# A change to a kernel

A Trainium2 kernel in raw Bass. Each change is traced through the code before it is run; then its result is given, and at the end why.

## The inputs

The reference program's inputs, by name, type and shape:

~~~text
x: float32 [128, 128, 2048]
itok_B_0_15: int32 [128]
itok_B_8_3872: int32 [128]
L0_cond_weights: float32 [16, 128, 128]
L1_cond_log_dt: float32 [128]
L1_cond_C: float32 [128, 64, 2]
L1_cond_log_A_real: float32 [128, 64]
L1_cond_A_imag: float32 [128, 64]
L1_cond_D: float32 [128]
~~~

## The kernel

This version passes the check below. Parts that the changes do not touch are left out, as marked.

~~~python
import concourse.bass as bass
from concourse import mybir
from contextlib import ExitStack
B, H, T = 128, 128, 2048
P = 128
N = 64
NCOND = 16
CHUNK = 256
NSEG = 2
SEG = T // NSEG
NCH = SEG // CHUNK
NBLK = SEG // P
BANK = 512
NQ = SEG // BANK
SLOTS = 4
GROUPS = H // SLOTS
AHEAD = 4
ROWS_FIRST = B + AHEAD
SETUP = 2, 4, 19, 20, 28, 29
ROW_GROUPS = (B - AHEAD) // SLOTS
PAD = 1024
PIECE = 256
COPIES = 16
KROW = P + CHUNK
KCOPIES = COPIES * KROW // P
ROUND = 12582912.0
LOG2E = 1.4426950408889634
LN2 = (0.693359375, -2.12194440e-4)
TWO_PI = (6.28125, 1.9350051879882812e-3, 3.019915981956752e-7)
INV_2PI = 0.15915494309189535
SIN_SCALE = 6.283185
EXP_POLY = [1 / 5040, 1 / 720, 1 / 120, 1 / 24, 1 / 6, 0.5, 1.0, 1.0]
HIGH, LOW = 17, 16
NEXP = HIGH + LOW
NTRIG = 2 * NEXP
COL_P1, COL_P2, COL_Q1, COL_Q2 = 0, HIGH, 2 * HIGH, 2 * HIGH + LOW
COL_M, COL_R, COL_DP = NTRIG, NTRIG + 2, NTRIG + 4
NCOL = NTRIG + 6
HS = 16
C_EYE, C_SWAP, C_ONES, C_TAU, C_OFF, C_EXP, C_DELTA = 0, 128, 256, 384, 384 + NTRIG, 384 + 2 * NTRIG, 384 + 2 * NTRIG + NEXP
NCONST = C_DELTA + CHUNK
def s4d_program(nc, x, cond, length, weights, log_dt, c_in, log_a_real, a_imag, d_in, const_in, out):
    fp32, fp32r, int32, uint8 = mybir.dt.float32, mybir.dt.float32r, mybir.dt.int32, mybir.dt.uint8
    ALU = mybir.AluOpType
    ACT = mybir.ActivationFunctionType
    x1_dram = [nc.dram_tensor(f"x1_scratch{i}", (B, H * SEG + PAD), fp32, kind="Internal").ap() for i in range(NSEG)]
    k_dram = nc.dram_tensor("k_scratch", (H, 3, KCOPIES, P), fp32, kind="Internal").ap()
    b_dram = nc.dram_tensor("b_scratch", (H, P, 4 * P), fp32, kind="Internal").ap()
    edge_dram = nc.dram_tensor("edge_scratch", (H, P, B), fp32, kind="Internal").ap()
    ctx = ExitStack()
    with ctx:
        def sb(name, shape, dt=fp32):
            return ctx.enter_context(nc.sbuf_tensor(name, shape, dt))
        def sem(name):
            return ctx.enter_context(nc.semaphore(name))
        views = ExitStack()
        tile_r = [views.enter_context(nc.sbuf_tensor(f"tile_r{i}", [P, SEG], fp32r)) for i in range(SLOTS)]
        k_cols_r = views.enter_context(nc.sbuf_tensor("k_cols_r", [P, P], fp32r))
        views.close()
        decay = sb("decay", [P, H, NEXP])
# ... lines 61 to 81 left out
        par = [sb(f"par{i}", [P, NCOL]) for i in range(SLOTS)]
# ... lines 83 to 86 left out
        halves = sb("halves", [P, N])
        m_mat = [sb(f"m_mat{i}", [P, P + 1]) for i in range(2)]
        r_mat = [sb(f"r_mat{i}", [P, P]) for i in range(SLOTS)]
# ... lines 90 to 101 left out
        def early(name, shape):
            return set_up.enter_context(nc.sbuf_tensor(name, shape, fp32))
# ... lines 104 to 123 left out
        bank = [ctx.enter_context(nc.psum_tensor(f"bank{i}", [P, BANK], fp32)) for i in range(8)]
# ... lines 125 to 153 left out
        x2_stored = [sem(f"x2_stored{i}") for i in range(SLOTS)]
        par_ready = sem("par_ready")
        e_ready = sem("e_ready")
        mats_ready = sem("mats_ready")
        gen_made = sem("gen_made")
        b_half = sem("b_half")
        b_stored = [sem(f"b_stored{i}") for i in range(SLOTS)]
        b_loaded = [sem(f"b_loaded{i}") for i in range(SLOTS)]
        b_ready = sem("b_ready")
        e_half = sem("e_half")
        e_split = sem("e_split")
        k_kept = sem("k_kept")
        k_turned = sem("k_turned")
# ... lines 167 to 183 left out
        def exp_steps(eng, link, dst, work, work_i):
            v, k, r, p = work
            link(eng.tensor_scalar(v, v, -87.0, 88.0, ALU.max, ALU.min))
            link(eng.tensor_scalar(k, v, LOG2E, ROUND, ALU.mult, ALU.add))
            link(eng.tensor_scalar(k, k, -ROUND, None, ALU.add))
            link(eng.tensor_scalar(r, k, -LN2[0], None, ALU.mult))
            link(eng.tensor_tensor(r, r, v, ALU.add))
            link(eng.tensor_scalar(v, k, -LN2[1], None, ALU.mult))
            link(eng.tensor_tensor(r, r, v, ALU.add))
            link(eng.tensor_scalar(work_i, k, 127.0, float(2 ** 23), ALU.add, ALU.mult))
            link(eng.tensor_scalar(p, r, EXP_POLY[0], EXP_POLY[1], ALU.mult, ALU.add))
            for c in EXP_POLY[2:]:
                link(eng.tensor_tensor(p, p, r, ALU.mult))
                link(eng.tensor_scalar(p, p, c, None, ALU.add))
            link(eng.tensor_tensor(dst, p, work_i.bitcast(fp32), ALU.mult))
        def row_groups(eng, group, *setup):
            group(0)
            for first, last, share in zip((1,) + SETUP, SETUP + (GROUPS,), setup + (None,)):
                with eng.Fori(first, last) as g:
                    group(g)
                if share:
                    share()
            for g in range(GROUPS, ROWS_FIRST // SLOTS):
                group(g)
        def channel_groups(eng, group):
# ... lines 209 to 216 left out
            group(NSEG * GROUPS - 1, 1, False)
        def later(g, j, seg, d):
            k, gd = g * SLOTS + (j + d), g + (j + d) // SLOTS
            if isinstance(g, int):
                if k >= NSEG * H:
                    return None
                seg = k // H
            return seg, k, gd
        def states_before(seg, k):
            return k * NCH if seg == 0 else k * (NCH - 1) + H
        def splits_before(seg, k):
            return k * (NCH - 1) if seg == 0 else k * NCH - H
        def mats_before(seg, k):
            return k * 2 if seg == 0 else k + H
        def e_before(seg, k):
            return k * 3
        block = ctx.enter_context(nc.Block())
        NSETUP = 7
        @block.sync
        def _(sp):
# ... lines 237 to 245 left out
            def load_row(n, j, seg, b):
                if not (isinstance(n, int) and n < SLOTS):
                    sp.wait_ge(row_made, n * NQ - (SLOTS - 1) * NQ)
                sp.dma_start(row_x[j][:, :], x[bass.ds(b, 1), :, seg * SEG:(seg + 1) * SEG].rearrange("a c t -> (a c) t")).then_inc(x_loaded[j], 16)
            def rows(g, seg):
                for j in range(SLOTS):
                    n = g * SLOTS + j
                    load_row(n, j, seg, n if seg == 0 else n - B)
            def load_x1(seg, k, j, gd):
                if isinstance(k, int) and k % H == 0:
                    for i in range(SLOTS):
                        sp.wait_ge(x1_stored[i], 16 * (B // SLOTS) * (seg + 1))
                if not (isinstance(k, int) and k < SLOTS):
                    sp.wait_ge(x2_stored[j], gd * 16 * NQ if seg == 0 else gd * 16 + 16 * GROUPS)
                sp.dma_start(tile[j], x1_dram[seg][:, bass.ds(k * SEG - seg * H * SEG, SEG)]).then_inc(x1_loaded[j], 16)
            def store_kernel(k, j):
                i = j % 2
                sp.wait_ge(k_ready, k + 1)
                sp.dma_start(k_dram[bass.ds(k, 1), :, :, :].rearrange("a n s w -> (a s) n w"), k_rows[i][:, :, :]).then_inc(k_stored[i], 16)
            def load_toeplitz(seg, k, j, gd):
                if seg == 0:
                    sp.wait_ge(k_stored[j % 2], gd * 32 + (j // 2 + 1) * 16)
                else:
                    sp.wait_ge(y_made, k * NQ - 3 * NQ)
                row = k_dram[bass.ds(k - seg * H, 1), 0:1, 0:1, 0:1]
                for n, dst, first in ((1, t_hi[j][:, :].bitcast(fp32), 0), (2, t_lo[j][:, :].bitcast(fp32), 0), (0, toep[j][:, :], P)):
                    skewed = bass.AP(row.tensor, row.offset + (n * KCOPIES * P + first), [[KROW + P // COPIES, COPIES], [1, P // COPIES], [1, CHUNK - first]])
                    sp.dma_start(dst, skewed).then_inc(toep_loaded[j], 16)
            def store_x2_half(k, j, q):
                sp.wait_ge(y_taken, k * NQ + (q + 1))
                sp.dma_start(out[:, bass.ds(k, 1), q * BANK:(q + 1) * BANK].rearrange("b a t -> b (a t)"), tile[j][:, q * BANK:(q + 1) * BANK]).then_inc(x2_stored[j], 16)
            def load_edge(k, j):
                i = j % 2
                if isinstance(k, int) and k < H + 2:
                    sp.wait_ge(edge_saved[i], 16 * (H // 2))
                else:
                    sp.wait_ge(s_split, k * NCH - (2 * NCH + H - 1))
                    sp.wait_ge(s_made, k * (NCH - 1) + (H + 1 - 2 * (NCH - 1)))
                sp.dma_start(edge[i][:, :], edge_dram[bass.ds(k - H, 1), :, :].rearrange("a n b -> (a n) b")).then_inc(edge_loaded[i], 16)
            def load_b(k, j):
                if isinstance(k, int) and k < H + SLOTS:
                    sp.wait_ge(b_stored[j], 16 * GROUPS)
                sp.wait_ge(y_made, k * NQ - 3 * NQ)
                sp.dma_start(b_mat[j][:, :, :, :].bitcast(fp32).rearrange("s h a n -> s (h a n)"), b_dram[bass.ds(k - H, 1), :, :].rearrange("a s n -> (a s) n")).then_inc(b_loaded[j], 16)
            rows(0, 0)
            with sp.Fori(1, SETUP[-1] + 1) as g:
                rows(g, 0)
            store_kernel(0, 0)
            with sp.Fori(SETUP[-1] + 1, GROUPS) as g:
                rows(g, 0)
            for g in range(GROUPS, ROWS_FIRST // SLOTS):
                rows(g, 1)
            load_toeplitz(0, 0, 0, 0)
            sp.wait_ge(par_ready, 1)
            load_x1(0, 0, 0, 0)
            store_kernel(1, 1)
            load_x1(0, 1, 1, 0)
            for n in range(ROWS_FIRST, ROWS_FIRST + 3):
                load_row(n, n % SLOTS, 1, n - B)
            def interleaved(g, with_rows):
                for j in range(SLOTS):
                    k = g * SLOTS + j
                    after, then, third = (later(g, j, 0, d) for d in (1, 2, 3))
                    j1, j2, j3 = ((j + d) % SLOTS for d in (1, 2, 3))
                    load_x1(then[0], k + 2, j2, then[2])
                    if after[0] == 0:
                        load_toeplitz(0, k + 1, j1, after[2])
                    if then[0] == 1:
                        load_toeplitz(1, k + 2, j2, then[2])
                    if then[0] == 0:
                        store_kernel(k + 2, j2)
                    if not (isinstance(k, int) and k == 0):
                        store_x2_half(k - 1, j3, 1)
                    if with_rows and not (isinstance(g, int) and k + 3 >= B - AHEAD):
                        load_row(k + ROWS_FIRST + 3, j3, 1, k + AHEAD + 3)
                    if third[0] == 1:
                        load_b(k + 3, j3)
                    store_x2_half(k, j, 0)
                    sp.wait_ge(s_ready, states_before(0, k) + NCH)
# ... lines 325 to 327 left out
                if isinstance(g, int) and g == GROUPS - 1:
                    store_x2_half(k, j, 1)
                    load_x1(1, k + 3, j3, third[2])
                    sp.wait_ge(b_stored[j], 16 * GROUPS)
            def last_segment(g):
                for j in range(SLOTS):
# ... lines 334 to 346 left out
        def _(pool):
            done = [0]
            def link(ins):
                done[0] += 1
                ins.then_inc(pool_step, 1)
                pool.wait_ge(pool_step, done[0])
# ... lines 353 to 356 left out
            def bc(ap, k):
                return ap.unsqueeze(2).to_broadcast([P, HS, k])
# ... lines 359 to 382 left out
            def make_e(seg, k, j):
                if not (isinstance(k, int) and k < SLOTS):
                    pool.wait_ge(gen_made, k - 1 if seg == 0 else H)
                    pool.wait_ge(k_kept, k - 3 if seg == 0 else H)
                    pool.wait_ge(e_split, k - 3)
                    pool.wait_ge(e_ready, e_before(seg, k))
                if seg == 0:
                    pool.tensor_copy(m_mat[j % 2][:, P:P + 1], ck_all[:, bass.ds(k, 1)])
                pool.tensor_copy(par[j][:, :], table[:, bass.ds(k - seg * H, 1), :].rearrange("p a k -> p (a k)")).then_inc(par_ready, 1)
                pool.wait_ge(par_ready, k + 1)
                for n, (p0, q0) in enumerate(((COL_P1, COL_Q1), (COL_P2, COL_Q2))):
                    pool.tensor_tensor(outer[:, n, :].rearrange("p (a b) -> p a b", b=LOW),
                                       par[j][:, p0:p0 + LOW].unsqueeze(2).to_broadcast([P, LOW, LOW]),
                                       par[j][:, q0:q0 + LOW].unsqueeze(1).to_broadcast([P, LOW, LOW]),
                                       ALU.mult).then_inc(e_ready, 1)
                pool.wait_ge(e_ready, e_before(seg, k) + 2)
                pool.tensor_tensor(e_mat[j][:, :], outer[:, 0, CHUNK - 1::-1], outer[:, 1, CHUNK - 1::-1], ALU.add).then_inc(e_ready, 1)
            for k in range(SLOTS):
                if k:
                    pool.wait_ge(e_ready, e_before(0, k))
                if k >= 2:
                    pool.wait_ge(gen_made, k - 1)
                make_e(0, k, k)
            pool.wait_ge(w_halved, 1)
            def store_b(k, j):
                pool.wait_ge(b_ready, k + 1)
                pool.dma_start(b_dram[bass.ds(k, 1), :, :].rearrange("a s n -> (a s) n"), b_mat[j][:, :, :, :].bitcast(fp32).rearrange("s h a n -> s (h a n)")).then_inc(b_stored[j], 16)
            def split_row(m, j):
                i, n = j % 2, m + ROWS_FIRST
                which = pool.value_load(cond_sb[0:1, bass.ds(n, 1)], min_val=0, max_val=NCOND - 1)
                pool.wait_ge(row_made, n * NQ - NQ)
                whole, half = (a[:, bass.ds(which, 1), :].rearrange("c k d -> c (k d)") for a in (w_all, w_all_hi))
                pool.tensor_copy(w_hi[i][:, :], half)
                pool.tensor_tensor(w_lo[i][:, :], whole, half.bitcast(fp32), ALU.subtract)
                pool.wait_ge(row_halved, m + 1)
                for at in range(0, SEG, PIECE):
                    cols = slice(at, at + PIECE)
                    last = pool.tensor_tensor(x_lo[i][:, cols], row_x[j][:, cols], x_hi[i][:, cols].bitcast(fp32), ALU.subtract)
                last.then_inc(row_split, 1)
            split_row(0, 0)
            for k in range(2):
                store_b(k, k)
            def channels(g, with_rows):
                for j in range(SLOTS):
                    store_b(g * SLOTS + (j - 2), (j + 2) % SLOTS)
                    make_e(0, g * SLOTS + j, j)
                    if with_rows or j < 3:
                        split_row(g * SLOTS + (j - 3), (j + 1) % SLOTS)
            with pool.Fori(1, ROW_GROUPS) as g:
                channels(g, True)
            for g in range(ROW_GROUPS, GROUPS):
                channels(g, False)
            for k in range(H - 2, H):
                store_b(k, k % SLOTS)
            with pool.Fori(GROUPS, NSEG * GROUPS) as g:
                for j in range(SLOTS):
                    make_e(1, g * SLOTS + j, j)
        @block.scalar
        def _(act):
            def base_sines():
                act.wait_ge(base_arg, 1)
                nc.scalar.activation(trig_out[:, :, :], trig_arg[:, :, :], ACT.Sin, scale=SIN_SCALE).then_inc(base_trig, 1)
            def pick_w(n, j):
                if isinstance(n, int) and n == 0:
                    act.wait_ge(w_ready, 1)
                if not (isinstance(n, int) and n < SLOTS):
                    act.wait_ge(row_made, n * NQ - (SLOTS - 1) * NQ)
                which = act.value_load(cond_sb[0:1, bass.ds(n, 1)], min_val=0, max_val=NCOND - 1)
                nc.scalar.activation(w_sel[j][:, :], w_all[:, bass.ds(which, 1), :].rearrange("c k d -> c (k d)"), ACT.Copy).then_inc(w_picked, 1)
            def halve_x(m, j, q):
                i, n, cols = j % 2, m + ROWS_FIRST, slice(q * BANK, (q + 1) * BANK)
                if q == 0:
                    act.wait_ge(row_made, n * NQ - NQ)
                    act.wait_ge(x_loaded[j], n * 4 + (16 - j * 4))
                ins = nc.scalar.activation(x_hi[i][:, cols], row_x[j][:, cols], ACT.Copy)
                if q == NQ - 1:
                    ins.then_inc(row_halved, 1)
            def take_row(n, j, q, from_bank):
                if q == 0 and not (isinstance(n, int) and n < SLOTS):
                    act.wait_ge(x1_stored[j], n * 4 - j * 4)
                act.wait_ge(row_made, n * NQ + (q + 1))
                nc.scalar.activation(row_y[j][:, q * BANK:(q + 1) * BANK], from_bank[:, :], ACT.Copy).then_inc(row_taken, 1)
            def store_row(n, j, seg, b):
                act.wait_ge(row_taken, n * NQ + NQ)
                act.dma_start(x1_dram[seg][bass.ds(b, 1), 0:H * SEG].rearrange("a (h t) -> (a h) t", t=SEG), row_y[j][:, :]).then_inc(x1_stored[j], 16)
            def rows(g):
                for j in range(SLOTS):
                    n = g * SLOTS + j
                    for q in range(NQ):
                        take_row(n, j, q, bank[(j % 2) * NQ + q])
                        if q == 0:
                            pick_w(n + 2, (j + 2) % SLOTS)
                    if isinstance(g, int) and g >= GROUPS:
                        store_row(n, j, 1, n - B)
                    else:
                        store_row(n, j, 0, n)
            def keep_parameters():
                act.wait_ge(turned_done, 5)
                for n, dst in enumerate((ar_t[:, :], f_t[:, :], table[:, :, COL_M], table[:, :, COL_M + 1])):
                    last = nc.scalar.activation(dst, bank[4][:, n * P:(n + 1) * P], ACT.Copy)
                last.then_inc(turned_kept, 1)
                nc.scalar.activation(ck_all[:, :], bank[5][:, 0:P], ACT.Copy).then_inc(turned_kept, 1)
            def make_sines(half):
                act.wait_ge(sin_arg, H // HS)
                part = table[:, half * (H // 2):(half + 1) * (H // 2), 0:NTRIG]
                nc.scalar.activation(part, part, ACT.Sin, scale=SIN_SCALE).then_inc(sin_done, 1)
            def keep_b(k, j):
                act.wait_ge(gen_made, k + 1)
                if not (isinstance(k, int) and k < SLOTS):
                    act.wait_ge(b_stored[j], k * 4 - j * 4)
                nc.scalar.activation(b_hi[j], b_part, ACT.Copy).then_inc(b_half, 1)
            def halve_e(seg, k, j):
                act.wait_ge(e_ready, e_before(seg, k) + 3)
                if not (isinstance(k, int) and k < SLOTS):
                    act.wait_ge(y_made, k * NQ - 3 * NQ)
                nc.scalar.activation(e_hi[j][:, :], e_mat[j][:, :], ACT.Copy).then_inc(e_half, 1)
            def first_matrices(k):
                for e in ((0, 1), (2,))[k]:
                    halve_e(0, e, e)
                keep_b(k, k)
            act.wait_ge(consts_in, 16 * (NSETUP + 1))
            act.wait_ge(w_in, 32)
            nc.scalar.activation(eye_r[:, :], eye, ACT.Copy).then_inc(eye_made, 1)
            pick_w(0, 0)
            pick_w(1, 1)
            row_groups(act, rows, base_sines, keep_parameters, lambda: make_sines(0), lambda: make_sines(1), lambda: first_matrices(0), lambda: first_matrices(1))
            def keep_u(k, j, q):
                act.wait_ge(u_made, k * NQ + (q + 1))
                blocks = t_bank[q][:, :].rearrange("s (k b) -> s k b", b=B)
                nc.scalar.activation(u_odd[j % 2][:, 2 * q:2 * q + 2, :], blocks[:, 1::2, :], ACT.Copy)
                nc.scalar.activation(u_hi[j % 2][:, 4 * q:4 * q + 4, :], blocks, ACT.Copy).then_inc(u_half, 1)
            def keep_s(seg, k, j, c):
                made = states_before(seg, k) + c
                act.wait_ge(s_made, made)
                if c == NCH and not (isinstance(k, int) and k < 2):
                    act.wait_ge(edge_saved[j % 2], k * 8 - j % 2 * 8)
                dst = edge[j % 2] if c == NCH else state[c]
                nc.scalar.activation(dst[:, :], s_bank[j % 2][:, (c - 1) * P:c * P], ACT.Copy).then_inc(s_ready, 1)
                if c < NCH:
                    act.wait_ge(s_ready, made)
                    nc.scalar.activation(s_hi[c][:, :], state[c][:, :], ACT.Copy).then_inc(s_half, 1)
            def store_x2(k, j):
                act.wait_ge(y_taken, k * NQ + NQ)
                act.dma_start(out[:, bass.ds(k - H, 1), SEG:2 * SEG].rearrange("b a t -> b (a t)"), tile[j]).then_inc(x2_stored[j], 16)
            def halve_edge(k, j, gd):
                act.wait_ge(edge_loaded[j % 2], gd * 32 + (j // 2 + 1) * 16 - 16 * H // 2)
                act.wait_ge(y_made, k * NQ)
                nc.scalar.activation(s_hi[0][:, :], edge[j % 2][:, :], ACT.Copy).then_inc(s_half, 1)
            keep_b(2, 2)
            for q in range(NQ):
                keep_u(0, 0, q)
            nc.scalar.activation(w_all_hi[:, :, :], w_all[:, :, :], ACT.Copy).then_inc(w_halved, 1)
            for q in range(NQ):
                halve_x(0, 0, q)
            def channels(g, seg, with_rows):
                for j in range(SLOTS):
                    k = g * SLOTS + j
                    j1, j3 = (j + 1) % SLOTS, (j + 3) % SLOTS
                    after, third = later(g, j, seg, 1), later(g, j, seg, 3)
                    next_row = with_rows and not (isinstance(g, int) and k + 1 >= B - AHEAD)
                    if seg == 1:
                        halve_edge(k, j, g)
                    if third and seg == 0:
                        halve_e(third[0], k + 3, j3)
                    if next_row:
                        for q in range(NQ):
                            halve_x(k + 1, j1, q)
                    keep_s(seg, k, j, 1)
                    if after:
                        keep_u(k + 1, j1, 0)
                    keep_s(seg, k, j, 2)
                    if after:
                        keep_u(k + 1, j1, 1)
                    keep_s(seg, k, j, 3)
                    if with_rows:
                        take_row(k + ROWS_FIRST, j, 0, row_bank)
                    if not (isinstance(k, int) and k == 0) and (with_rows or (seg == 0 and k == B - AHEAD)):
                        store_row(k + (ROWS_FIRST - 1), (j + 3) % SLOTS, 1, k + (AHEAD - 1))
                    if third and third[0] == 0:
                        keep_b(k + 3, j3)
                    if seg == 0:
                        keep_s(seg, k, j, NCH)
                    if with_rows:
                        take_row(k + ROWS_FIRST, j, 1, row_bank)
                    if seg == 1:
                        if third:
                            halve_e(1, k + 3, j3)
                        store_x2(k, j)
            channel_groups(act, channels)
        @block.vector
        def _(dve):
            done = [0]
            def link(ins):
                done[0] += 1
                ins.then_inc(dve_step, 1)
                dve.wait_ge(dve_step, done[0])
# ... lines 579 to 611 left out
            def complex_mult(o_re, o_im, a_re, a_im, b_re, b_im, conj=False):
                link(v.tensor_tensor(w0, a_re, b_re, ALU.mult))
                link(v.tensor_tensor(w1, a_im, b_im, ALU.mult))
                link(v.tensor_tensor(o_re, w0, w1, ALU.add if conj else ALU.subtract))
                link(v.tensor_tensor(w0, a_im, b_re, ALU.mult))
                link(v.tensor_tensor(w1, a_re, b_im, ALU.mult))
                link(v.tensor_tensor(o_im, w0, w1, ALU.subtract if conj else ALU.add))
# ... lines 619 to 625 left out
            for n, (one, two) in enumerate(((ar, ar), (trig_arg[:, 0, :], trig_arg[:, 0, :]), (lr, li), (li, lr), (c2r, c2i))):
# ... lines 627 to 631 left out
                else:
                    v.tensor_copy(turned[:, n, N:P], two).then_inc(base_done, 1)
            dve.wait_ge(steps_made, 1)
            link(v.tensor_scalar(mask[:, :], step_i, len_f[:, 0:1], None, ALU.is_lt))
            v.tensor_tensor(halves[:, :], eye[:, 0:N], swap[:, 0:N], ALU.add).then_inc(halves_made, 1)
            dve.wait_ge(turned_kept, 2)
            for q in range(H // HS):
                hs = slice(q * HS, (q + 1) * HS)
                link(v.tensor_tensor(ex[0][:, :].rearrange("p (h k) -> p h k", k=NEXP), ar_t[:, hs].unsqueeze(2).to_broadcast([P, HS, NEXP]),
                                     tau_exp.unsqueeze(1).to_broadcast([P, HS, NEXP]), ALU.mult))
                exp_steps(v, link, decay_cols[:, q * HS * NEXP:(q + 1) * HS * NEXP], [e[:, :] for e in ex[0:4]], ex_i[:, :])
            dve.sem_inc(decay_done, 1)
            def mats(seg, k, j):
                i, p = j % 2, par[j]
                dve.wait_ge(par_ready, k + 1)
                if seg == 0 and not (isinstance(k, int) and k < 2):
                    dve.wait_ge(gen_made, k - 1)
                if not (isinstance(k, int) and k < 4):
                    dve.wait_ge(y_made, k * NQ - 3 * NQ)
                def pairs(dst, col):
                    return v.tensor_tensor(dst.rearrange("p (a n) -> p a n", a=2), halves[:, :].unsqueeze(1).to_broadcast([P, 2, N]),
                                           p[:, col:col + 2].unsqueeze(2).to_broadcast([P, 2, N]), ALU.mult)
                pairs(r_mat[j][:, :], COL_R).then_inc(mats_ready, 1)
                if seg == 0:
                    pairs(m_mat[i][:, 0:P], COL_M).then_inc(mats_ready, 1)
            def keep_k(k, j):
                dve.wait_ge(b_half, k + 1)
                if isinstance(k, int) and k == 0:
                    dve.wait_ge(pad_zeroed, 1)
                else:
                    dve.wait_ge(k_turned, k)
                columns = k_cols[:, 0:KCOPIES].rearrange("p (s n) -> p s n", n=KROW // P)
                v.tensor_tensor(columns[:, :, 0:2], k_part.unsqueeze(1).to_broadcast([P, COPIES, 2]),
                                par[j][:, COL_DP:COL_DP + 2].unsqueeze(1).to_broadcast([P, COPIES, 2]), ALU.add).then_inc(k_kept, 1)
            def split_k(k, j):
                i, row = j % 2, k_rows[j % 2]
                dve.wait_ge(k_turned, k + 1)
                if not (isinstance(k, int) and k < 2):
                    dve.wait_ge(k_stored[i], k * 8 - i * 8)
                v.tensor_copy(row[:, 1, :].bitcast(fp32r), k_turn).then_inc(k_half, 1)
                v.tensor_copy(row[:, 0, :], k_turn)
                dve.wait_ge(k_half, k + 1)
                v.tensor_tensor(row[:, 2, :].bitcast(fp32r), k_turn, row[:, 1, :], ALU.subtract).then_inc(k_ready, 1)
            def split_b(k, j):
                dve.wait_ge(b_half, k + 1)
                v.tensor_tensor(b_lo[j], b_part, b_hi[j].bitcast(fp32), ALU.subtract).then_inc(b_ready, 1)
            def split_e(k, j):
                dve.wait_ge(e_half, k + 1)
                v.tensor_tensor(e_lo[j][:, :], e_mat[j][:, :], e_hi[j][:, :].bitcast(fp32), ALU.subtract).then_inc(e_split, 1)
            def split_u(k, j, q):
                dve.wait_ge(u_half, k * NQ + (q + 1))
                blocks = slice(4 * q, 4 * q + 4)
                v.tensor_tensor(u_lo[j % 2][:, blocks, :], t_bank[q][:, :].rearrange("s (k b) -> s k b", b=B),
                                u_hi[j % 2][:, blocks, :].bitcast(fp32), ALU.subtract).then_inc(u_ready, 1)
            def split_s(seg, k, j, c):
                dve.wait_ge(s_half, splits_before(seg, k) + (c + seg))
                whole = edge[j % 2] if c == 0 else state[c]
                v.tensor_tensor(s_lo[c][:, :], whole[:, :], s_hi[c][:, :].bitcast(fp32), ALU.subtract).then_inc(s_split, 1)
            def take_y(seg, k, j, q):
                dve.wait_ge(y_made, k * NQ + (q + 1))
                dve.sem_inc(y_seen, 1)
                cols = slice(q * BANK, (q + 1) * BANK)
                v.copy_predicated(tile[j][:, cols], mask[:, seg * SEG + q * BANK:seg * SEG + (q + 1) * BANK], y_bank[q][:, :]).then_inc(y_taken, 1)
            for k in range(2):
                mats(0, k, k)
                split_e(k, k)
            for k in range(3):
                keep_k(k, k)
                split_b(k, k)
                if k == 0:
                    mats(0, 2, 2)
                    split_e(2, 2)
                if k < 2:
                    split_k(k, k)
            for q in range(NQ):
                split_u(0, 0, q)
            def channels(g, seg, with_rows):
                for j in range(SLOTS):
                    k = g * SLOTS + j
                    j1, j3 = (j + 1) % SLOTS, (j + 3) % SLOTS
                    after, third = later(g, j, seg, 1), later(g, j, seg, 3)
                    then = later(g, j, seg, 2)
                    makes = third and third[0] == 0
                    if seg == 1:
                        split_s(seg, k, j, 0)
                    if third:
                        mats(third[0], k + 3, j3)
                    if third and seg == 0:
                        split_e(k + 3, j3)
                    split_s(seg, k, j, 1)
                    if then and then[0] == 0:
                        split_k(k + 2, (j + 2) % SLOTS)
                    if after:
                        split_u(k + 1, j1, 0)
                    split_s(seg, k, j, 2)
                    if after:
                        split_u(k + 1, j1, 1)
                    split_s(seg, k, j, 3)
                    take_y(seg, k, j, 0)
                    if makes:
                        keep_k(k + 3, j3)
                        split_b(k + 3, j3)
                    if third and seg == 1:
                        split_e(k + 3, j3)
                    take_y(seg, k, j, 1)
            channel_groups(dve, channels)
        @block.tensor
        def _(pe):
            mm = nc.tensor.matmul
            pe.wait_ge(w_in, 32)
            def turn_parameters():
                pe.wait_ge(base_done, 1)
                for n in range(5):
                    nc.tensor.transpose(bank[4 + n // 4][:, (n % 4) * P:(n % 4 + 1) * P], turned[:, n, :], eye).then_inc(turned_done, 1)
            def row_product(n, j, q, to_bank):
                if q == 0:
                    pe.wait_ge(x_loaded[j], n * 4 + (16 - j * 4))
                    pe.wait_ge(w_picked, n + 1)
                if not (isinstance(n, int) and n < 2):
                    pe.wait_ge(row_taken, n * NQ + (q + 1 - 2 * NQ))
                mm(to_bank[:, :], w_sel[j][:, :], row_x[j][:, q * BANK:(q + 1) * BANK], start=True, stop=True).then_inc(row_made, 1)
            def rows(g):
                for j in range(SLOTS):
                    for q in range(NQ):
                        row_product(g * SLOTS + j, j, q, bank[(j % 2) * NQ + q])
            def turn(k, j, q):
                if not (isinstance(k, int) and k == 0):
                    pe.wait_ge(u_ready, k * NQ + (q - 1))
                for n in range(4):
                    at = (4 * q + n) * P
                    ins = nc.tensor.transpose(t_bank[q][:, n * P:(n + 1) * P].bitcast(fp32r), tile_r[j][:, at:at + P], eye_r[:, :])
                ins.then_inc(u_made, 1)
            def make_mats(k, j):
                i = j % 2
                pe.wait_ge(e_ready, e_before(0, k) + 3)
                pe.wait_ge(mats_ready, mats_before(0, k) + 2)
                if not (isinstance(k, int) and k == 0):
                    pe.wait_ge(b_ready, k)
                    pe.wait_ge(k_ready, k)
                for p in range(2):
                    ins = mm(gen_part[:, p, :], e_mat[j][:, p * P:(p + 1) * P], m_mat[i][:, :], start=True, stop=True)
                ins.then_inc(gen_made, 1)
            def turn_k(k, j):
                pe.wait_ge(k_kept, k + 1)
                pe.wait_ge(b_ready, k + 1)
                nc.tensor.transpose(gen_bank[:, BANK - P:BANK].bitcast(fp32r), k_cols_r[:, :], eye_r[:, :]).then_inc(k_turned, 1)
            def split_mm(to, w_hi, w_lo, m_hi, m_lo, start, stop):
                mm(to, w_hi, m_hi, start=start, stop=False, skip_group_check=True)
                mm(to, w_hi, m_lo, start=False, stop=False, skip_group_check=True)
                return mm(to, w_lo, m_hi, start=False, stop=stop, skip_group_check=True)
            def row_in_parts(m, j, q):
                i, cols = j % 2, slice(q * BANK, (q + 1) * BANK)
                if q == 0:
                    pe.wait_ge(row_split, m + 1)
                pe.wait_ge(row_taken, m * NQ + (ROWS_FIRST * NQ + q))
                split_mm(row_bank[:, :], w_hi[i][:, :], w_lo[i][:, :], x_hi[i][:, cols], x_lo[i][:, cols], start=True, stop=True).then_inc(row_made, 1)
            def drive(seg, k, j):
                i, n = j % 2, NCH - seg
                if seg == 0:
                    pe.wait_ge(b_ready, k + 1)
                else:
                    pe.wait_ge(b_loaded[j], k * 4 + (16 - j * 4 - 4 * H))
                pe.wait_ge(u_ready, k * NQ + NQ)
                if not (isinstance(k, int) and k < 2):
                    pe.wait_ge(s_ready, states_before(seg, k - 1))
                u = [a[i][:, :, :].rearrange("s (c p) b -> s c p b", p=2)[:, 0:n, :, :] for a in (u_hi, u_lo)]
                for p in range(2):
                    ins = split_mm(s_bank[i][:, 0:n * P], b_hi[j][:, p, :], b_lo[j][:, p, :], u[0][:, :, p, :], u[1][:, :, p, :],
                                   start=(p == 0), stop=(p == 1))
                if seg == 0:
                    ins.then_inc(s_made, 1)
# ... lines 803 to 810 left out
            def chunk_columns(c):
                return y_bank[c // 2][:, (c % 2) * CHUNK:(c % 2 + 1) * CHUNK]
            def from_chunk(k, j, c):
                i, y = j % 2, chunk_columns(c)
                split_mm(y, u_hi[i][:, 2 * c, :], u_lo[i][:, 2 * c, :], t_hi[j][:, CHUNK - 1::-1], t_lo[j][:, CHUNK - 1::-1], start=(c % 2 == 0), stop=False)
                mm(y[:, P:CHUNK], u_odd[i][:, c, :], toep[j][:, P - 1::-1], start=False, stop=True, skip_group_check=True)
            def from_state(seg, k, j, c):
                pe.wait_ge(s_split, splits_before(seg, k) + (c + seg))
                ins = split_mm(chunk_columns(c), s_hi[c][:, :], s_lo[c][:, :], e_hi[j][:, CHUNK - 1::-1], e_lo[j][:, CHUNK - 1::-1], start=False, stop=True)
                if c % 2:
                    ins.then_inc(y_made, 1)
            def channels(g, seg, with_rows):
                for j in range(SLOTS):
                    k = g * SLOTS + j
                    j1, j2, j3 = ((j + d) % SLOTS for d in (1, 2, 3))
                    after, then, third = (later(g, j, seg, d) for d in (1, 2, 3))
                    drive(seg, k, j)
                    if seg == 1:
                        pe.wait_ge(mats_ready, mats_before(1, k) + 1)
                    pe.wait_ge(toep_loaded[j], k * 12 + (48 - j * 12))
                    pe.wait_ge(e_split, k + 1)
                    for c in range(NCH):
                        if c >= 1 - seg and c < NCH - seg:
                            advance(seg, k, j, c)
                        if c % 2 == 0 and not (isinstance(k, int) and k == 0):
                            pe.wait_ge(y_taken, k * NQ + (c // 2 - 1))
                        from_chunk(k, j, c)
                        if c == 2 and third and third[0] == 0:
                            make_mats(k + 3, j3)
                        if c - 1 >= 1 - seg:
                            from_state(seg, k, j, c - 1)
                        if c == 0 and then and then[0] == 0:
                            turn_k(k + 2, j2)
                        if c == 0 and after:
                            pe.wait_ge(x1_loaded[j1], after[2] * 16 + 16)
                            for q in range(NQ):
                                turn(k + 1, j1, q)
                        if with_rows and c % 2:
                            row_in_parts(k, j, c // 2)
                    from_state(seg, k, j, NCH - 1)
            def second_matrices():
                pe.wait_ge(eye_made, 1)
                pe.wait_ge(pad_zeroed, 1)
                turn_k(0, 0)
                make_mats(1, 1)
            row_groups(pe, rows, None, turn_parameters, None, None, lambda: make_mats(0, 0), second_matrices)
            turn_k(1, 1)
            make_mats(2, 2)
            pe.wait_ge(turned_kept, 2)
            pe.wait_ge(row_taken, ROWS_FIRST * NQ)
            pe.wait_ge(x1_loaded[0], 16)
# ... lines 862 to 865 left out
_INS = ["x", "itok_B_0_15", "itok_B_8_3872", "L0_cond_weights", "L1_cond_log_dt", "L1_cond_C",
# ... lines 867 to 869 left out
    rows = np.arange(P)
# ... lines 871 to 881 left out
def kernel(**inputs):
# ... lines 883 to 887 left out
    for name, a in [(n, np.ascontiguousarray(inputs[n])) for n in _INS] + [("constants", _constants(np))]:
        arrays[f"in_{name}"] = a
        args.append(nc.dram_tensor(f"in_{name}", a.shape, mybir.dt.from_np(a.dtype), kind="ExternalInput").ap())
    out = nc.dram_tensor("out_0", (B, H, T), mybir.dt.float32, kind="ExternalOutput").ap()
# ... lines 892 to 895 left out
~~~

## The check

Each version is built for the chip and then run in the instruction-level simulator with its race detector on. The run must end, and the outputs must be finite and agree with the reference within bounds. A version can fail by a data race, a semaphore race, a deadlock, NaN or inf, wrong values, a read of memory that it has not written, or a refusal by the build. The simulator fills memory that was never written with NaN and refuses most reads of bytes that still belong to an earlier tile. The race detector takes semaphore waits and drains, with what follows from them, as order. Queue order serves between TensorE's matmuls and transposes, except in the row-tile case below; on another engine it does not order a compute instruction's write after an earlier compute instruction's read, whatever the distance. It also counts as data races, when nothing orders them, two engines on one PSUM bank and 32-partition quadrant, reads included; two matmuls from different row tiles of one tiling mode into one bank and quadrant; and two Pool instructions in which different Q7 cores both read or both write the same 16 partitions, the cores being counted from each operand's start partition. A wait on an engine's compute instruction covers its earlier compute instructions. Most reads of SBUF or PSUM bytes last written under another tensor's name are refused, padding included.

## Change 1, to the kernel above

~~~diff
--- before.py
+++ after.py
@@ -16,7 +16,7 @@
 GROUPS = H // SLOTS
 AHEAD = 4
 ROWS_FIRST = B + AHEAD
-SETUP = 2, 4, 19, 20, 28, 29
+SETUP = 2, 4, 19, 20, 28, 29, 30, 31
 ROW_GROUPS = (B - AHEAD) // SLOTS
 PAD = 1024
 PIECE = 256
@@ -154,7 +154,8 @@
         x2_stored = [sem(f"x2_stored{i}") for i in range(SLOTS)]
         par_ready = sem("par_ready")
         e_ready = sem("e_ready")
-        mats_ready = sem("mats_ready")
+        m_ready = sem("m_ready")
+        r_ready = sem("r_ready")
         gen_made = sem("gen_made")
         b_half = sem("b_half")
         b_stored = [sem(f"b_stored{i}") for i in range(SLOTS)]
@@ -226,8 +227,6 @@
             return k * NCH if seg == 0 else k * (NCH - 1) + H
         def splits_before(seg, k):
             return k * (NCH - 1) if seg == 0 else k * NCH - H
-        def mats_before(seg, k):
-            return k * 2 if seg == 0 else k + H
         def e_before(seg, k):
             return k * 3
         block = ctx.enter_context(nc.Block())
@@ -288,17 +287,17 @@
                 sp.wait_ge(y_made, k * NQ - 3 * NQ)
                 sp.dma_start(b_mat[j][:, :, :, :].bitcast(fp32).rearrange("s h a n -> s (h a n)"), b_dram[bass.ds(k - H, 1), :, :].rearrange("a s n -> (a s) n")).then_inc(b_loaded[j], 16)
             rows(0, 0)
-            with sp.Fori(1, SETUP[-1] + 1) as g:
+            with sp.Fori(1, SETUP[-1]) as g:
                 rows(g, 0)
             store_kernel(0, 0)
-            with sp.Fori(SETUP[-1] + 1, GROUPS) as g:
-                rows(g, 0)
+            rows(SETUP[-1], 0)
+            store_kernel(1, 1)
             for g in range(GROUPS, ROWS_FIRST // SLOTS):
                 rows(g, 1)
             load_toeplitz(0, 0, 0, 0)
             sp.wait_ge(par_ready, 1)
             load_x1(0, 0, 0, 0)
-            store_kernel(1, 1)
+            store_kernel(2, 2)
             load_x1(0, 1, 1, 0)
             for n in range(ROWS_FIRST, ROWS_FIRST + 3):
                 load_row(n, n % SLOTS, 1, n - B)
@@ -307,17 +306,17 @@
                     k = g * SLOTS + j
                     after, then, third = (later(g, j, 0, d) for d in (1, 2, 3))
                     j1, j2, j3 = ((j + d) % SLOTS for d in (1, 2, 3))
-                    load_x1(then[0], k + 2, j2, then[2])
                     if after[0] == 0:
                         load_toeplitz(0, k + 1, j1, after[2])
                     if then[0] == 1:
                         load_toeplitz(1, k + 2, j2, then[2])
-                    if then[0] == 0:
-                        store_kernel(k + 2, j2)
                     if not (isinstance(k, int) and k == 0):
                         store_x2_half(k - 1, j3, 1)
+                    load_x1(then[0], k + 2, j2, then[2])
                     if with_rows and not (isinstance(g, int) and k + 3 >= B - AHEAD):
                         load_row(k + ROWS_FIRST + 3, j3, 1, k + AHEAD + 3)
+                    if third[0] == 0:
+                        store_kernel(k + 3, j3)
                     if third[0] == 1:
                         load_b(k + 3, j3)
                     store_x2_half(k, j, 0)
@@ -397,12 +396,12 @@
                                        ALU.mult).then_inc(e_ready, 1)
                 pool.wait_ge(e_ready, e_before(seg, k) + 2)
                 pool.tensor_tensor(e_mat[j][:, :], outer[:, 0, CHUNK - 1::-1], outer[:, 1, CHUNK - 1::-1], ALU.add).then_inc(e_ready, 1)
-            for k in range(SLOTS):
-                if k:
+            for k in range(SLOTS + 1):
+                if 0 < k < SLOTS:
                     pool.wait_ge(e_ready, e_before(0, k))
-                if k >= 2:
+                if 2 <= k < SLOTS:
                     pool.wait_ge(gen_made, k - 1)
-                make_e(0, k, k)
+                make_e(0, k, k % SLOTS)
             pool.wait_ge(w_halved, 1)
             def store_b(k, j):
                 pool.wait_ge(b_ready, k + 1)
@@ -420,20 +419,19 @@
                     last = pool.tensor_tensor(x_lo[i][:, cols], row_x[j][:, cols], x_hi[i][:, cols].bitcast(fp32), ALU.subtract)
                 last.then_inc(row_split, 1)
             split_row(0, 0)
-            for k in range(2):
+            for k in range(3):
                 store_b(k, k)
             def channels(g, with_rows):
                 for j in range(SLOTS):
-                    store_b(g * SLOTS + (j - 2), (j + 2) % SLOTS)
-                    make_e(0, g * SLOTS + j, j)
+                    store_b(g * SLOTS + (j - 1), (j + 3) % SLOTS)
                     if with_rows or j < 3:
+                        make_e(0, g * SLOTS + (j + 1), (j + 1) % SLOTS)
                         split_row(g * SLOTS + (j - 3), (j + 1) % SLOTS)
             with pool.Fori(1, ROW_GROUPS) as g:
                 channels(g, True)
             for g in range(ROW_GROUPS, GROUPS):
                 channels(g, False)
-            for k in range(H - 2, H):
-                store_b(k, k % SLOTS)
+            store_b(H - 1, (H - 1) % SLOTS)
             with pool.Fori(GROUPS, NSEG * GROUPS) as g:
                 for j in range(SLOTS):
                     make_e(1, g * SLOTS + j, j)
@@ -497,7 +495,7 @@
                     act.wait_ge(y_made, k * NQ - 3 * NQ)
                 nc.scalar.activation(e_hi[j][:, :], e_mat[j][:, :], ACT.Copy).then_inc(e_half, 1)
             def first_matrices(k):
-                for e in ((0, 1), (2,))[k]:
+                for e in ((0, 1), (2,), (), ())[k]:
                     halve_e(0, e, e)
                 keep_b(k, k)
             act.wait_ge(consts_in, 16 * (NSETUP + 1))
@@ -505,7 +503,8 @@
             nc.scalar.activation(eye_r[:, :], eye, ACT.Copy).then_inc(eye_made, 1)
             pick_w(0, 0)
             pick_w(1, 1)
-            row_groups(act, rows, base_sines, keep_parameters, lambda: make_sines(0), lambda: make_sines(1), lambda: first_matrices(0), lambda: first_matrices(1))
+            row_groups(act, rows, base_sines, keep_parameters, lambda: make_sines(0), lambda: make_sines(1), lambda: first_matrices(0), lambda: first_matrices(1),
+                       lambda: first_matrices(2), lambda: first_matrices(3))
             def keep_u(k, j, q):
                 act.wait_ge(u_made, k * NQ + (q + 1))
                 blocks = t_bank[q][:, :].rearrange("s (k b) -> s k b", b=B)
@@ -528,7 +527,6 @@
                 act.wait_ge(edge_loaded[j % 2], gd * 32 + (j // 2 + 1) * 16 - 16 * H // 2)
                 act.wait_ge(y_made, k * NQ)
                 nc.scalar.activation(s_hi[0][:, :], edge[j % 2][:, :], ACT.Copy).then_inc(s_half, 1)
-            keep_b(2, 2)
             for q in range(NQ):
                 keep_u(0, 0, q)
             nc.scalar.activation(w_all_hi[:, :, :], w_all[:, :, :], ACT.Copy).then_inc(w_halved, 1)
@@ -538,7 +536,7 @@
                 for j in range(SLOTS):
                     k = g * SLOTS + j
                     j1, j3 = (j + 1) % SLOTS, (j + 3) % SLOTS
-                    after, third = later(g, j, seg, 1), later(g, j, seg, 3)
+                    after, third, fourth = (later(g, j, seg, d) for d in (1, 3, 4))
                     next_row = with_rows and not (isinstance(g, int) and k + 1 >= B - AHEAD)
                     if seg == 1:
                         halve_edge(k, j, g)
@@ -558,8 +556,8 @@
                         take_row(k + ROWS_FIRST, j, 0, row_bank)
                     if not (isinstance(k, int) and k == 0) and (with_rows or (seg == 0 and k == B - AHEAD)):
                         store_row(k + (ROWS_FIRST - 1), (j + 3) % SLOTS, 1, k + (AHEAD - 1))
-                    if third and third[0] == 0:
-                        keep_b(k + 3, j3)
+                    if fourth and fourth[0] == 0:
+                        keep_b(k + 4, j)
                     if seg == 0:
                         keep_s(seg, k, j, NCH)
                     if with_rows:
@@ -641,19 +639,19 @@
                                      tau_exp.unsqueeze(1).to_broadcast([P, HS, NEXP]), ALU.mult))
                 exp_steps(v, link, decay_cols[:, q * HS * NEXP:(q + 1) * HS * NEXP], [e[:, :] for e in ex[0:4]], ex_i[:, :])
             dve.sem_inc(decay_done, 1)
-            def mats(seg, k, j):
-                i, p = j % 2, par[j]
+            def pairs(dst, j, col):
+                return v.tensor_tensor(dst.rearrange("p (a n) -> p a n", a=2), halves[:, :].unsqueeze(1).to_broadcast([P, 2, N]),
+                                       par[j][:, col:col + 2].unsqueeze(2).to_broadcast([P, 2, N]), ALU.mult)
+            def pair_m(k, j):
                 dve.wait_ge(par_ready, k + 1)
-                if seg == 0 and not (isinstance(k, int) and k < 2):
+                if not (isinstance(k, int) and k < 2):
                     dve.wait_ge(gen_made, k - 1)
-                if not (isinstance(k, int) and k < 4):
+                pairs(m_mat[j % 2][:, 0:P], j, COL_M).then_inc(m_ready, 1)
+            def pair_r(k, j):
+                dve.wait_ge(par_ready, k + 1)
+                if not (isinstance(k, int) and k < SLOTS):
                     dve.wait_ge(y_made, k * NQ - 3 * NQ)
-                def pairs(dst, col):
-                    return v.tensor_tensor(dst.rearrange("p (a n) -> p a n", a=2), halves[:, :].unsqueeze(1).to_broadcast([P, 2, N]),
-                                           p[:, col:col + 2].unsqueeze(2).to_broadcast([P, 2, N]), ALU.mult)
-                pairs(r_mat[j][:, :], COL_R).then_inc(mats_ready, 1)
-                if seg == 0:
-                    pairs(m_mat[i][:, 0:P], COL_M).then_inc(mats_ready, 1)
+                pairs(r_mat[j][:, :], j, COL_R).then_inc(r_ready, 1)
             def keep_k(k, j):
                 dve.wait_ge(b_half, k + 1)
                 if isinstance(k, int) and k == 0:
@@ -692,17 +690,18 @@
                 dve.sem_inc(y_seen, 1)
                 cols = slice(q * BANK, (q + 1) * BANK)
                 v.copy_predicated(tile[j][:, cols], mask[:, seg * SEG + q * BANK:seg * SEG + (q + 1) * BANK], y_bank[q][:, :]).then_inc(y_taken, 1)
-            for k in range(2):
-                mats(0, k, k)
-                split_e(k, k)
-            for k in range(3):
-                keep_k(k, k)
-                split_b(k, k)
-                if k == 0:
-                    mats(0, 2, 2)
-                    split_e(2, 2)
-                if k < 2:
-                    split_k(k, k)
+            for k in range(SLOTS):
+                if k < 3:
+                    pair_r(k, k)
+                pair_m(k, k)
+                if k < 3:
+                    split_e(k, k)
+                if k:
+                    keep_k(k - 1, k - 1)
+                    split_b(k - 1, k - 1)
+                    split_k(k - 1, k - 1)
+            keep_k(3, 3)
+            split_b(3, 3)
             for q in range(NQ):
                 split_u(0, 0, q)
             def channels(g, seg, with_rows):
@@ -710,17 +709,18 @@
                     k = g * SLOTS + j
                     j1, j3 = (j + 1) % SLOTS, (j + 3) % SLOTS
                     after, third = later(g, j, seg, 1), later(g, j, seg, 3)
-                    then = later(g, j, seg, 2)
-                    makes = third and third[0] == 0
+                    fourth = later(g, j, seg, 4)
                     if seg == 1:
                         split_s(seg, k, j, 0)
                     if third:
-                        mats(third[0], k + 3, j3)
+                        pair_r(k + 3, j3)
+                    if fourth and fourth[0] == 0:
+                        pair_m(k + 4, j)
                     if third and seg == 0:
                         split_e(k + 3, j3)
                     split_s(seg, k, j, 1)
-                    if then and then[0] == 0:
-                        split_k(k + 2, (j + 2) % SLOTS)
+                    if third and third[0] == 0:
+                        split_k(k + 3, j3)
                     if after:
                         split_u(k + 1, j1, 0)
                     split_s(seg, k, j, 2)
@@ -728,9 +728,9 @@
                         split_u(k + 1, j1, 1)
                     split_s(seg, k, j, 3)
                     take_y(seg, k, j, 0)
-                    if makes:
-                        keep_k(k + 3, j3)
-                        split_b(k + 3, j3)
+                    if fourth and fourth[0] == 0:
+                        keep_k(k + 4, j)
+                        split_b(k + 4, j)
                     if third and seg == 1:
                         split_e(k + 3, j3)
                     take_y(seg, k, j, 1)
@@ -764,7 +764,7 @@
             def make_mats(k, j):
                 i = j % 2
                 pe.wait_ge(e_ready, e_before(0, k) + 3)
-                pe.wait_ge(mats_ready, mats_before(0, k) + 2)
+                pe.wait_ge(m_ready, k + 1)
                 if not (isinstance(k, int) and k == 0):
                     pe.wait_ge(b_ready, k)
                     pe.wait_ge(k_ready, k)
@@ -822,11 +822,10 @@
             def channels(g, seg, with_rows):
                 for j in range(SLOTS):
                     k = g * SLOTS + j
-                    j1, j2, j3 = ((j + d) % SLOTS for d in (1, 2, 3))
-                    after, then, third = (later(g, j, seg, d) for d in (1, 2, 3))
+                    j1, j3 = (j + 1) % SLOTS, (j + 3) % SLOTS
+                    after, third, fourth = (later(g, j, seg, d) for d in (1, 3, 4))
                     drive(seg, k, j)
-                    if seg == 1:
-                        pe.wait_ge(mats_ready, mats_before(1, k) + 1)
+                    pe.wait_ge(r_ready, k + 1)
                     pe.wait_ge(toep_loaded[j], k * 12 + (48 - j * 12))
                     pe.wait_ge(e_split, k + 1)
                     for c in range(NCH):
@@ -835,12 +834,12 @@
                         if c % 2 == 0 and not (isinstance(k, int) and k == 0):
                             pe.wait_ge(y_taken, k * NQ + (c // 2 - 1))
                         from_chunk(k, j, c)
-                        if c == 2 and third and third[0] == 0:
-                            make_mats(k + 3, j3)
+                        if c == 2 and fourth and fourth[0] == 0:
+                            make_mats(k + 4, j)
                         if c - 1 >= 1 - seg:
                             from_state(seg, k, j, c - 1)
-                        if c == 0 and then and then[0] == 0:
-                            turn_k(k + 2, j2)
+                        if c == 0 and third and third[0] == 0:
+                            turn_k(k + 3, j3)
                         if c == 0 and after:
                             pe.wait_ge(x1_loaded[j1], after[2] * 16 + 16)
                             for q in range(NQ):
@@ -848,14 +847,13 @@
                         if with_rows and c % 2:
                             row_in_parts(k, j, c // 2)
                     from_state(seg, k, j, NCH - 1)
-            def second_matrices():
+            def more_matrices(k):
                 pe.wait_ge(eye_made, 1)
                 pe.wait_ge(pad_zeroed, 1)
-                turn_k(0, 0)
-                make_mats(1, 1)
-            row_groups(pe, rows, None, turn_parameters, None, None, lambda: make_mats(0, 0), second_matrices)
-            turn_k(1, 1)
-            make_mats(2, 2)
+                turn_k(k - 1, k - 1)
+                make_mats(k, k)
+            row_groups(pe, rows, None, turn_parameters, None, None, lambda: make_mats(0, 0), lambda: more_matrices(1),
+                       lambda: more_matrices(2), lambda: more_matrices(3))
             pe.wait_ge(turned_kept, 2)
             pe.wait_ge(row_taken, ROWS_FIRST * NQ)
             pe.wait_ge(x1_loaded[0], 16)
~~~

### Trace

1. The diff, in order.
- SETUP gains 30 and 31.
- mats_ready splits into m_ready and r_ready, and mats_before goes.
- SP: set-up loads are re-cut around store_kernel(0), (1) and (2). In the loop load_x1 moves after the toeplitz load and half store, and store_kernel goes from k+2 to k+3.
- Pool: make_e(4) joins the prelude, store_b moves from n+2 to n+3, make_e from n+4 to n+5.
- ACT: first_matrices gets four calls, and keep_b moves to k+4 (slot j).
- DVE: mats becomes pair_r(k+3) and pair_m(k+4); split_k goes to k+3, keep_k and split_b to k+4.
- PE: turn_k goes to k+3 and make_mats to k+4. An r_ready wait covers both segments.

2. row_groups counts. (1,)+SETUP has 9 entries, and so has SETUP+(GROUPS,). ACT passes 8 shares and PE 8, each plus None. The loops end with [28,29), [29,30), [30,31), [31,32), then group 32. SP loads groups 1..30, 31, then 32. Nothing is dropped.

3. Set-up deadlock? After group 27 come PE make_mats(0) and ACT halve_e(0), halve_e(1), keep_b(0). DVE does pair_r/pair_m 0, split_e(0), pair_r/pair_m 1, split_e(1) (e_half 2, available), keep_k(0), split_b(0); then split_k(0) waits for k_turned 1. more_matrices(1) after group 28 gives it, and k_ready 1 lets make_mats(1) go.
- DVE trip 2 needs e_half 3; halve_e(2) stands before keep_b(1) in first_matrices(1). more_matrices(2) after group 29 supplies k_turned 2, then gen_made 3.
- DVE trip 3: split_k(2) waits k_stored[0] ≥ 2*8 = 16, that is store_kernel(0). SP reaches it after rows(30), whose last load needs row_made 240, rows 0..119, group 29. PE has those before more_matrices(3), so no cycle.
- store_kernel(1) needs k_ready 2, from more_matrices(2). store_kernel(2) needs k_ready 3, from more_matrices(3). gen_made 4 frees keep_b(3), then keep_k(3) and split_b(3).

4. Pool prelude, k=4: is par[0] free? make_e waits gen_made 3, k_kept 1, e_split 1, e_ready 12. keep_k(0) is covered by k_kept 1; pair_r(0) and pair_m(0) precede split_e(0). make_mats(2), last reader of m_mat[0], is gen_made 3. All come before w_halved is needed.

5. par in the steady loop. keep_k(k) now runs at iteration k-4 while pair_r(k) runs at k-3, so k_kept no longer shows pair_r done. Can make_e(k) overwrite par under pair_r(k-4)? `pool.wait_ge(e_split, k - 3)` covers split_e(k-4), issued by DVE after pair_r(k-4) in both segments. Closed. At k=128 the wait is 125, which covers pair_r(124).

6. b_hi[j] is the slot drive(k) is reading. keep_b(k+4, j) waits gen_made k+5. In PE iteration k, drive(k) is issued before make_mats(k+4) at c == 2, and PE matmuls complete in program order, so the increment covers drive. b_stored[j] ≥ 16(g+1) for k=4g+j covers store_b(k). split_b(k+4) follows b_half k+5. For k=0: gen_made 5, b_stored[0] ≥ 16; the store was issued in the Pool prelude.

7. gen_bank. turn_k(k+3) waits k_kept k+4 and b_ready k+4, so ACT and DVE have left b_part and k_part. make_mats(k+4) waits k_ready k+4, so split_k(k+3) has left k_turn. keep_b then waits gen_made, and the DVE readers wait b_half. Two engines never hold the bank unordered.

8. k_rows and k_stored. split_k(k+3) waits for the store of k+1. load_toeplitz(k+1) waits on the same semaphore in SP iteration k, before store_kernel(k+3) is issued. At k=1, load 2 wants k_stored[0] ≥ 32, from stores 0 and 2; store 4 comes later in that trip. No foreign increment can meet the wait.

9. toep overwrite: load_toeplitz(k+1) reuses the slot of k-3. Its guard is the chain from turn_k(k+1), now in PE iteration k-2, at c == 0. All from_chunk of k-3 were issued in iteration k-3, and k_turned covers them. A margin remains. Segment 1 waits y_made directly.

10. r_mat and m_mat. pair_r(k+3) waits y_made 2k, channel k-1 complete, which is the old r_mat reader. The same wait protects e_lo for the following split_e. pair_m(k+4) waits gen_made k+3, so make_mats(k+2) has read m_mat[j%2]. PE waits r_ready k+1 and m_ready k+5. The body of advance is partly left out; the r_ready wait stands before every call to it.

11. Middle trip k=50 for a cycle. PE at c=0: turn_k(53) needs b_ready 54 from DVE trip 49. DVE: pair_m(54) needs par_ready 55, Pool step n=49. That step needs b_ready 53, gen_made 53, e_split 51, all older. split_k(53) follows split_s(50,1), which needs only drive and keep_s. make_mats(54) at c=2 then gets k_ready 54. SP store_kernel(53) follows load_row(185), whose wait of 364 means row 181 done, PE trip 49. The moved load_x1(52) stands behind half 1 of channel 49, whose y_taken 100 needs no x1 of 52. Progress holds.

12. Ends. Pool g=31 does store_b(123..126), make_e(125..127), split_row(121..123), then store_b(127): 32 stores per slot, 512. make_mats(127) is in PE trip 123; turn_k(127), split_k(127) and store_kernel(127) are in trip 124. `later` with d=4 crosses H only for k ≥ 124, group 31, which must be an int group already for d=3. channel_groups is partly left out; its final call in segment 1 is an int, so `fourth` is None there. Pool's Fori(1,31) reaches make_e(124) and joins make_e(125).

13. load_b(128) waits y_made 250; b_mat[0] was last written by keep_b(124) and split_b(124) in trip 120 and read by drive(124). Ordered. load_x1(1,128) still waits for every x1_stored ≥ 1024.

14. New timing in set-up: keep_b(2), keep_b(3) and split_k(1), (2) now run before the row groups end. Placement of b_mat and k_rows against the early buffers is left out. Slots 0 and 1 of b_mat and k_rows[0] were already written there. Operands keep their engines: Pool gets no PSUM, ACT and DVE read it.

15. The riskiest new access is keep_b(k+4) into the slot drive(k) reads; `act.wait_ge(gen_made, k + 1)` closes it. Next is par, closed by e_split. No fault is found; the unseen buffer placement leaves some risk. The forecast is a pass.

Verdict before the run: it passes the check (chance of passing: 83 in 100).

### Result

The version passed the check. It also gave the right result on a Trainium2 chip.

## Why change 1 passed

A near version failed with a data race:

~~~text
RaceCondition: Single-core race (core 0)
READ(k_cols_r) without proper synchronization with prior op WRITE(decay) which is DVE instruction #312, but this READ is only synchronized with DVE instructions through #311.
Prior Instruction I-4946 : DVE TensorTensor wait:S[k_turned]>=3 out=[dt.float32@decay_set+4096:[[4224, 128], [3, 16], [1, 2]]] in=[dt.float32@bank6_set+128:[[512, 128], [0, 16], [129, 2]], dt.float32@par3_set+70:[[72, 128], [0, 16], [1, 2]]] op=AluOpType.add  update:S[k_kept]++1
[cut]
~~~

From that version to this one:

~~~diff
--- before.py
+++ after.py
@@ -855,5 +855,4 @@
             row_groups(pe, rows, None, turn_parameters, None, None, lambda: make_mats(0, 0), lambda: more_matrices(1),
                        lambda: more_matrices(2), lambda: more_matrices(3))
-            turn_k(2, 2)
             pe.wait_ge(turned_kept, 2)
             pe.wait_ge(row_taken, ROWS_FIRST * NQ)
~~~

The easiest place to break is the single `k_cols` buffer in the re-cut PE prelude. `keep_k(k)` overwrites it after `dve.wait_ge(k_turned, k)`. `turn_k(k)` reads it through `k_cols_r` after `pe.wait_ge(k_kept, k + 1)`. The handshake holds only if each k is turned exactly once. `turn_k(k - 1, k - 1)` in `more_matrices` gives turns 0, 1 and 2. `turn_k(k + 3, j3)` in the loop gives 3 to 127.

The near version kept an extra `turn_k(2, 2)` after `row_groups`, although `more_matrices(3)` had already turned 2. The first turn raises `k_turned` to 3, which releases `keep_k(3)`. That is the DVE instruction I-4946, waiting on `k_turned` >= 3 and reading `par3`. The extra turn waits only for `k_kept` >= 3 and `b_ready` >= 3, already met, so its read is not ordered after DVE #312; the order through #311 comes from the earlier wait for `k_ready` >= 3 in `make_mats(3)`. The message names the `k_cols_r` read against that write; that the read is the extra turn follows from the one line that differs.

The deciding rule comes from the message: a read needs order with the prior write. The extra turn would also raise `k_turned` to 4, the count that `split_k(3)` waits for, before turn 3 (not run); `keep_k(4)` would still be held by `b_half` >= 5, which needs `make_mats(4)`, issued after turn 3.

The trace in hindsight. The forecast was right. Step 3 decided the prelude: it follows `more_matrices(1)` and `(2)` supplying `k_turned` 1 and 2, and `(3)` leading to `k_ready` 3. Step 12 follows the turns to 127. Step 7 quotes the `k_kept` and `b_ready` waits, but for `gen_bank`. No step names `k_cols` as a buffer whose rewrite must follow exactly one turn, nor the removed `turn_k(1, 1)` and `make_mats(2, 2)`, so the real risk was closed only in part. Steps 10, 12 and 14 lean on left-out lines and say so. The pass settles the doubt of step 14 about buffer placement under the earlier set-up writes, and the chip run gave the right result as well.

To carry over. When a software pipeline's depth is changed, list every index that the prelude and the loop give to each stage, and check that each single-buffer handshake, here `k_kept` against `k_turned`, runs exactly once per index.
